# A change to a kernel

A Trainium2 kernel in raw Bass. Each change is traced through the code before it is run; then its result is given, and at the end why.

## The inputs

From the reference program:

~~~python
kernel_name = 'mk_gps_d1_gnn_r32_d4ed6f'
~~~

The reference program's inputs, by name, type and shape:

~~~text
x: float32 [3125, 256]
src: int32 [50000]
dst: int32 [50000]
L0_gnn_Wq: float32 [256, 256]
L0_gnn_bq: float32 [256]
L0_gnn_Wk: float32 [256, 256]
L0_gnn_bk: float32 [256]
L0_gnn_Wv: float32 [256, 256]
L0_gnn_bv: float32 [256]
L0_gnn_Wskip: float32 [256, 256]
L0_gnn_bskip: float32 [256]
L0_gnn_gamma: float32 [256]
L0_gnn_beta: float32 [256]
L0_mix_Wq: float32 [4, 256, 256]
L0_mix_Wk: float32 [4, 256, 256]
L0_mix_Wv: float32 [4, 256, 256]
L0_mix_Wo: float32 [4, 256, 256]
L0_mix_bo: float32 [4, 256]
L0_mix_ln1_g: float32 [4, 256]
L0_mix_ln1_b: float32 [4, 256]
L0_mix_W1: float32 [4, 256, 1024]
L0_mix_b1: float32 [4, 1024]
L0_mix_W2: float32 [4, 1024, 256]
L0_mix_b2: float32 [4, 256]
L0_mix_ln2_g: float32 [4, 256]
L0_mix_ln2_b: float32 [4, 256]
L0_ffn_attention_mask: float32 [8, 1, 1, 128]
L0_ffn_wr: float32 [256, 1]
L0_ffn_br: float32 [1]
L0_ffn_w1: float32 [256, 1024]
L0_ffn_b1: float32 [1024]
L0_ffn_w2: float32 [1024, 256]
L0_ffn_b2: float32 [256]
~~~

## The kernel

This version passes the check below. Parts that the changes do not touch are left out, as marked.

~~~python
import concourse.bass as bass
from concourse import mybir
from contextlib import ExitStack
F32 = mybir.dt.float32
I32 = mybir.dt.int32
ALU = mybir.AluOpType
ACT = mybir.ActivationFunctionType
AX = mybir.AxisListType
N, E, HID, HEADS, LAYERS, FF = 3125, 50000, 256, 8, 4, 1024
DH = HID // HEADS
P = 125
NT = N // P
G = 5
NG = NT // G
C = HID // 128
KC = FF // 128
EPP = E // P
T = 5
NB = EPP // T
VW = DH + 1
AW = HEADS * VW
TW = AW + HEADS
W7 = T + 2
KVW = HID + AW
HEAD_ROWS = N
SKIP = 8000
BIG = 1e30
EPS = 1e-5
GNN_SCALE = float(DH) ** -0.5
MIX_SCALE = float(DH) ** -0.25
CONSTS = 4 + 4
KEPT = max(1, int(0.5 * N)) - 1
RSQRT_SEED = float(0x5F3759DF)
class Order:
    def __init__(self, engine, sem):
        self.engine, self.sem, self.base, self.n = engine, sem, 0, 0
    def mark(self, instruction):
        self.n += 1
        instruction.then_inc(self.sem, 1)
        return self.n
    def need(self, n):
        self.engine.wait_ge(self.sem, self.base + n)
    def link(self, instruction):
        self.need(self.mark(instruction))
def gps_kernel(nc, A, out):
    ctx = ExitStack()
    with ctx:
        def sb(name, shape, dt=F32):
            return ctx.enter_context(nc.sbuf_tensor(name, shape, dt))
        def sem(name):
            return ctx.enter_context(nc.semaphore(name))
        def dram(name, shape):
            return nc.dram_tensor(name, shape, F32, kind="Internal").ap()
        kv_tab = dram("kv_tab", [N, KVW])
        q_tab = dram("q_tab", [N, HID])
        run_tab = dram("run_tab", [N + P, TW])
        skip_d = dram("skip_d", [N, HID])
        xn_d = dram("xn_d", [N, HID])
        w_d = dram("w_d", [NT, P])
        xm = sb("xm", [P, NT, HID])
# ... lines 61 to 65 left out
        KV = sb("KV", [P, 2, T, KVW])
        QWB = sb("QWB", [P, N])
        ring = QWB[:, 0:G * HID].rearrange("p (j f) -> p j f", j=G)
        Q = QWB[:, 0:2 * T * HID].rearrange("p (k t f) -> p k t f", k=2, t=T)
        S = sb("S", [P, 2, T, TW])
# ... lines 71 to 74 left out
        P7 = sb("P7", [P, HEADS * W7 + 1])
        src_i = sb("src_i", [P, EPP], I32)
        dst_i = sb("dst_i", [P, EPP], I32)
        sct_i = sb("sct_i", [P, EPP], I32)
        same = sb("same", [P, EPP])
        idx = sb("idx", [P, 2, 3, T], I32)
        xh = sb("xh", [P, G, HID])
        dst_f = xh[:, :, :].rearrange("p j f -> p (j f)")[:, 0:EPP]
        goal = xh[:, :, :].rearrange("p j f -> p (j f)")[:, EPP:2 * EPP]
        ends = sb("ends", [P, 2])
        hT = sb("hT", [128, G, C, P])
        ek = xh
# ... lines 87 to 105 left out
        ident = sb("ident", [128, 128])
        ones = sb("ones", [128, 128])
        zeros = sb("zeros", [128, 129])
        iota_tile = sb("iota_tile", [P, NT])
        head_row = sb("head_row", [P, 1])
        bst = sb("bst", [P, G, 6])
        mv = sb("mv", [P, NT, 2])
        mvs = sb("mvs", [P, G, 2])
# ... lines 114 to 125 left out
        BD = sb("BD", [128, C, 128])
        BDT = sb("BDT", [128, C, 128])
        dg = BDT
        hd = sb("hd", [P, TW])
# ... lines 130 to 137 left out
        wcol = s40[:, 0:NT]
        wrow = kmx_b[0:NT, 0:P]
        cnt = BDT[0:P, :, :].rearrange("p c n -> p (c n)")[:, 0:3 * NT].rearrange("p (s n) -> p s n", s=3)
        LW = TW + 3 * HID
        fl = KV[:, :, :, :].rearrange("p a t f -> p (a t f)")[:, 0:G * LW].rearrange("p (j f) -> p j f", j=G)
        junk = KV[:, :, :, :].rearrange("p a t f -> p (a t f)")[:, 0:N]
        bank = [ctx.enter_context(nc.psum_tensor(f"bank{i}", [128, 512], F32)) for i in range(8)]
        def psT(j):
            return bank[j % 2][:, 0:C * P].rearrange("p (c n) -> p c n", c=C)
        def psQ(j):
            return bank[2 + j % 2][0:P, 0:HID]
        def psKV(j):
            return bank[4 + j % 2][0:P, :]
        def psQK(j):
            return bank[2 + j % 2][0:P, :]
        def psVS(j):
            return bank[4 + j % 2][0:P, :]
        def psY(j):
            return bank[6 + j % 2][0:P, 0:HID]
        def psH(j, half):
            return bank[2 + 2 * (j % 2) + half][:, 0:4 * P].rearrange("p (k n) -> p k n", k=4)
        def psC(c):
            return bank[2 + c][:, 0:129]
        def psB(j):
            return bank[2 + j % 2][0:P, 0:AW]
        psX, psM = bank[7], bank[4]
        s_x, s_idx, s_wg, s_const = sem("x_loaded"), sem("edges_loaded"), sem("gnn_weights_loaded"), sem("constants_loaded")
        s_wqkv, s_wo, s_w1, s_w2 = sem("wqkv_loaded"), sem("wo_loaded"), sem("w1_loaded"), sem("w2_loaded")
        s_vec = sem("last_vectors_loaded")
        gn = sem("made_constants")
        waited = sem("waited")
        xh_ready, pt_done, hT_ready = sem("xh_ready"), sem("transposed_plus_5"), sem("hT_ready_plus_2")
        xh_copied = sem("xh_copied_plus_1")
        gp_done, gp_free, gp_stored = sem("gnn_products_done"), sem("gnn_products_read_plus_2"), sem("gnn_rows_stored_plus_1")
        mix_start, tab_init = sem("value_ones_set"), sem("run_table_cleared")
        e_prep, e_gath, e_used, e_logit, e_exp, e_state, e_scat, e_idx = (
            sem("edge_tables_ready"), [sem(f"gathered{k}") for k in range(2)], sem("gather_buffer_used_plus_2"),
            sem("logits_ready"), sem("weights_ready"), sem("sums_ready"), [sem(f"scattered{k}_plus_16") for k in range(2)],
# ... lines 176 to 180 left out
        ctx_done, bd_ok, bdt, bdt_ok, m_done, m_ok = (sem("context_done_plus_1"), sem("context_scaled"), sem("context_transposed"),
                                                      sem("contextT_read"), sem("M_done"), sem("M_read_plus_1"))
        at_done, at_free = sem("attention_done"), sem("attention_read_plus_2")
        h_done, hg_ok, y_done, y_free = sem("hidden_done"), sem("gelu_done_plus_1"), sem("ffn_done"), sem("ffn_read_plus_2")
        hd_in, hd_used = sem("first_runs_loaded"), sem("boundary_ready")
        b_t, b_k, b_m, b_f, b_d, b_e = sem("keys_transposed"), sem("keys_ready"), sem("maxima_found"), sem("maxima_transposed"), sem("factor_logits_ready"), sem("factors_ready")
        f_in = [sem(f"rows_loaded{j}") for j in range(G)]
        f_used, oh_ok, oh_ps, oh_free = sem("rows_used_plus_1"), sem("onehots_ready"), sem("boundary_sums_plus_1"), sem("boundary_sums_read_plus_2")
        f_pre, f_gelu, f_xmx, x1_ok = sem("gnn_out_ready"), sem("gnn_gelu_done"), sem("residuals_added"), sem("x1_ready")
        w_ok, w_t, w_row, w_st, w_b = sem("w_ready"), sem("w_transposed"), sem("w_row_ready"), sem("w_stored"), sem("w_spread")
        f_y, o_ok, o_st = sem("ffn_rows_ready"), sem("out_ready"), sem("out_stored")
        dve_order, act_order, pool_order = sem("dve_order"), sem("act_order"), sem("pool_order")
        x_v = A["x"].rearrange("(n p) f -> p n f", p=P)
        out_v = out.rearrange("(n p) f -> p n f", p=P)
        kv_v = kv_tab.rearrange("(n p) f -> p n f", p=P)
        q_v = q_tab.rearrange("(n p) f -> p n f", p=P)
        skip_v = skip_d.rearrange("(n p) f -> p n f", p=P)
        xn_v = xn_d.rearrange("(n p) f -> p n f", p=P)
        run_v = run_tab.rearrange("(n p) f -> p n f", p=P)
        def row(v):
            return v.rearrange("(a n) -> a n", a=1)
        PER_LAYER = 3 * NT
        def w_a(L, i):
            return L * PER_LAYER + i + NT
        def w_c1(L, i):
            return L * PER_LAYER + i + 2 * NT
        def w_c2(L, i):
            return L * PER_LAYER + i + 3 * NT
        def w_f(i):
            return i + NT + LAYERS * PER_LAYER
        def settle(engine):
            engine.sem_inc(waited, 1)
        block = ctx.enter_context(nc.Block())
        @block.sync
        def _(sp):
            sp.dma_start(xm[:, :, :], x_v).then_inc(s_x, 16)
            for i, w in enumerate(("L0_gnn_Wq", "L0_gnn_Wk", "L0_gnn_Wv", "L0_gnn_Wskip")):
                sp.dma_start(w_big[:, :, i * HID:(i + 1) * HID], A[w].rearrange("(c k) n -> k c n", k=128)).then_inc(s_wg, 16)
            for i, b in enumerate(("L0_gnn_bq", "L0_gnn_bk", "L0_gnn_bv", "L0_gnn_bskip")):
                sp.dma_start(gnn_b[:, i * HID:(i + 1) * HID], row(A[b]).to_broadcast([P, HID])).then_inc(s_wg, 16)
            sp.dma_start(src_i[:, :], A["src"].rearrange("(p t) -> p t", p=P)).then_inc(s_idx, 16)
            sp.dma_start(dst_i[:, :], A["dst"].rearrange("(p t) -> p t", p=P)).then_inc(s_idx, 16)
            for t, (g_, b_) in ((ln1, ("L0_mix_ln1_g", "L0_mix_ln1_b")), (ln2, ("L0_mix_ln2_g", "L0_mix_ln2_b"))):
                for i, v in enumerate((g_, b_)):
                    sp.dma_start(t[:, i, :, :], A[v].rearrange("l (c k) -> k l c", k=128), allow_slow_non_contiguous=True).then_inc(s_const, 16)
            sp.dma_start(b1_mix[:, :, :], A["L0_mix_b1"].rearrange("l (c k) -> k l c", k=128), allow_slow_non_contiguous=True).then_inc(s_const, 16)
            sp.dma_start(b1_ffn[:, :], A["L0_ffn_b1"].rearrange("(c k) -> k c", k=128), allow_slow_non_contiguous=True).then_inc(s_const, 16)
            sp.dma_start(b2_row[:, :], row(A["L0_ffn_b2"])).then_inc(s_const, 16)
            sp.dma_start(br_b[:, :], row(A["L0_ffn_br"]).to_broadcast([P, 1])).then_inc(s_const, 16)
            sp.wait_ge(gn, 4)
            sp.dma_start(run_v, hd[:, :].unsqueeze(1).to_broadcast([P, NT + 1, TW])).then_inc(tab_init, 16)
            with sp.Fori(0, NG) as g:
                sp.wait_ge(gp_free, g * G + G + 2)
                settle(sp)
# ... lines 235 to 254 left out
            for i, v in enumerate(("L0_gnn_gamma", "L0_gnn_beta")):
                sp.dma_start(vecs[:, i, :], row(A[v]).to_broadcast([P, HID])).then_inc(s_vec, 16)
            sp.dma_start(vecs[:, 2, :], A["L0_ffn_wr"].rearrange("n a -> a n").to_broadcast([P, HID])).then_inc(s_vec, 16)
            for k in range(2):
                sp.wait_ge(e_scat[k], 16 + 16 * T * (NB // 2))
            sp.dma_start(hd[:, :], run_tab[HEAD_ROWS:HEAD_ROWS + P, :]).then_inc(hd_in, 16)
            sp.wait_ge(e_state, NB)
            sp.wait_ge(y_free, LAYERS * NT + 2)
            sp.dma_start(w_big[:, :, :], A["L0_ffn_w1"].rearrange("(c k) n -> k c n", k=128)).then_inc(s_w1, 16)
            sp.dma_start(w_down[:, :, :], A["L0_ffn_w2"].rearrange("(c k) n -> k c n", k=128)).then_inc(s_w2, 16)
            with sp.Fori(0, NG) as g:
                for j in range(G):
                    i = g * G + j
                    sp.wait_ge(f_used, g * G + 1)
                    sp.dma_start(fl[:, j:j + 1, 0:TW], run_v[:, bass.ds(i, 1), :]).then_inc(f_in[j], 16)
                    sp.dma_start(fl[:, j:j + 1, TW:TW + HID], skip_v[:, bass.ds(i, 1), :]).then_inc(f_in[j], 16)
                    sp.dma_start(fl[:, j:j + 1, TW + HID:TW + 2 * HID], xn_v[:, bass.ds(i, 1), :]).then_inc(f_in[j], 16)
                    sp.dma_start(fl[:, j:j + 1, TW + 2 * HID:LW], x_v[:, bass.ds(i, 1), :]).then_inc(f_in[j], 16)
# ... lines 273 to 281 left out
        def _(gp):
# ... lines 283 to 287 left out
            gp.memset(hd[:, AW:TW], -BIG).then_inc(gn, 1)
            gp.wait_ge(gn, 4)
            gp.iota(iota_tile[:, :], pattern=[[P, NT]], base=0, channel_multiplier=0, allow_small_or_imprecise_dtypes=True).then_inc(gn, 1)
            gp.iota(head_row[:, :], pattern=[[0, 1]], base=HEAD_ROWS, channel_multiplier=1, allow_small_or_imprecise_dtypes=True).then_inc(gn, 1)
            gp.affine_select(out=ident[:, :], in_=ident[:, :], compare_op=ALU.not_equal, fill=1.0, base=0,
                             pattern=[[-1, 128]], channel_multiplier=1).then_inc(gn, 1)
            def gather(b, k):
                gp.wait_ge(e_used, b + 1)
                order.mark(gp.tensor_copy(idx[:, k, 0, :], src_i[:, bass.ds(b * T, T)]))
                order.link(gp.tensor_copy(idx[:, k, 1, :], dst_i[:, bass.ds(b * T, T)]))
                settle(gp)
                for t in range(T):
                    gp.indirect_dma_start(out=KV[:, k, t, :], out_offset=None, in_=kv_tab,
                                          in_offset=bass.IndirectOffsetOnAxis(ap=idx[:, k, 0, t:t + 1], axis=0)).then_inc(e_gath[k], 16)
                    gp.indirect_dma_start(out=Q[:, k, t, :], out_offset=None, in_=q_tab,
                                          in_offset=bass.IndirectOffsetOnAxis(ap=idx[:, k, 1, t:t + 1], axis=0)).then_inc(e_gath[k], 16)
            def scatter(b, turn, k):
                gp.wait_ge(e_scat[k], turn * 16 * T + 16)
                order.link(gp.tensor_copy(idx[:, k, 2, :], sct_i[:, bass.ds(b * T, T)]))
                gp.wait_ge(e_state, b + 1)
                settle(gp)
                for t in range(T):
                    gp.indirect_dma_start(out=run_tab, out_offset=bass.IndirectOffsetOnAxis(ap=idx[:, k, 2, t:t + 1], axis=0),
                                          in_=S[:, k, t, :], in_offset=None, bounds_check=N + P - 1, oob_is_err=False).then_inc(e_scat[k], 16)
            gp.wait_ge(e_prep, 1)
            gp.wait_ge(gp_stored, 5 * 16 * NG + 1)
            gp.wait_ge(tab_init, 16)
            for k in range(2):
                gp.indirect_dma_start(out=run_tab, out_offset=bass.IndirectOffsetOnAxis(ap=sct_i[:, EPP - 1:EPP], axis=0),
                                      in_=S[:, k, 0, :], in_offset=None, bounds_check=N + P - 1, oob_is_err=False).then_inc(e_scat[k], 16)
            gather(0, 0)
            gather(1, 1)
            scatter(0, 0, 0)
            PER = 2 * 3
            start = order.n
            with gp.Fori(0, NB // 2 - 1) as r:
                order.base, order.n = start + r * PER, 0
                gather(2 * r + 2, 0)
                scatter(2 * r + 1, r, 1)
                gather(2 * r + 3, 1)
                scatter(2 * r + 2, r + 1, 0)
                assert order.n == PER
            order.base, order.n = 0, start + (NB // 2 - 1) * PER
            scatter(NB - 1, NB // 2 - 1, 1)
            gp.wait_ge(s_vec, 3 * 16)
            gp.wait_ge(y_free, LAYERS * NT + 2)
            gp.iota(iota_row[:, :], pattern=[[1, P]], base=0, channel_multiplier=0, allow_small_or_imprecise_dtypes=True).then_inc(gn, 1)
            gp.affine_select(out=lower[:, :], in_=ones[0:P, 0:P], compare_op=ALU.is_gt, fill=0.0, base=0,
                             pattern=[[-1, P]], channel_multiplier=1).then_inc(gn, 1)
            base = order.n
            with gp.Fori(0, NG) as g:
                order.base, order.n = base + g * G, 0
                for j in range(G):
                    xr = fl[:, j, TW + 2 * HID:LW]
                    gp.wait_ge(f_in[j], g * 64 + 64)
                    order.link(gp.tensor_tensor(xr, xr, xm[:, g * G + j, :], ALU.add))
                    gp.tensor_tensor(xr, xr, vecs[:, 1, :], ALU.add).then_inc(f_xmx, 1)
                assert order.n == G
        @block.vector
        def _(v):
            order = Order(v, dve_order)
            link, mark, need = order.link, order.mark, order.need
            total = [0]
            def enter(register, per):
                order.base, order.n = total[0] + register * per, 0
            def leave(turns, per):
                assert order.n == per, (order.n, per)
                total[0] += turns * per
                order.base, order.n = 0, total[0]
            def straight():
                total[0] = order.n
            def inv_std(n0, n):
                a, y, t = nr_v[:, 0:n], nr_i[:, 0:n].bitcast(F32), nr_t[:, 0:n]
                link(nc.vector.tensor_scalar(a, mv[:, bass.ds(n0, n), 1], EPS, None, ALU.add))
                link(nc.vector.tensor_scalar(nr_i[:, 0:n], nr_v[:, 0:n].bitcast(I32), -0.5, RSQRT_SEED, ALU.mult, ALU.add))
                for step in range(3):
                    link(nc.vector.tensor_tensor(t, y, y, ALU.mult))
                    link(nc.vector.tensor_tensor(t, t, a, ALU.mult))
                    link(nc.vector.tensor_scalar(t, t, -0.5, 1.5, ALU.mult, ALU.add))
                    link(nc.vector.tensor_tensor(rstd[:, bass.ds(n0, n)] if step == 2 else y, y, t, ALU.mult))
            INV = 14
            v.sem_inc(pt_done, G)
            for s in (xh_copied, gp_stored, hg_ok, ctx_done, m_ok, oh_ps, f_used):
                v.sem_inc(s, 1)
            v.sem_inc(hT_ready, 2)
            v.sem_inc(gp_free, 2)
# ... lines 374 to 378 left out
            v.sem_inc(at_free, 2)
            v.sem_inc(y_free, 2)
            v.sem_inc(oh_free, 2)
            v.wait_ge(s_idx, 32)
            v.wait_ge(gn, 7)
            link(nc.vector.tensor_copy(dst_f[:, :], dst_i[:, :]))
            mark(nc.vector.memset(same[:, 0:1], 0.0))
            link(nc.vector.tensor_tensor(same[:, 1:EPP], dst_f[:, 1:EPP], dst_f[:, 0:EPP - 1], ALU.is_equal))
            link(nc.vector.tensor_scalar(goal[:, :], dst_f[:, :], -1.0, head_row[:, 0:1], ALU.mult, ALU.add))
            link(nc.vector.scalar_tensor_tensor(out=goal[:, :], in0=dst_f[:, :], scalar=dst_f[:, 0:1], in1=goal[:, :],
                                                op0=ALU.is_equal, op1=ALU.mult))
            link(nc.vector.tensor_tensor(goal[:, :], goal[:, :], dst_f[:, :], ALU.add))
            link(nc.vector.scalar_tensor_tensor(out=goal[:, 0:EPP - 1], in0=same[:, 1:EPP], scalar=float(SKIP), in1=goal[:, 0:EPP - 1],
                                                op0=ALU.mult, op1=ALU.add))
            link(nc.vector.memset(goal[:, EPP - 1:EPP], float(SKIP)))
            link(nc.vector.tensor_copy(sct_i[:, :], goal[:, :]))
            mark(nc.vector.tensor_copy(ends[:, 0:1], dst_f[:, 0:1]))
            link(nc.vector.tensor_copy(ends[:, 1:2], dst_f[:, EPP - 1:EPP]))
            mark(nc.vector.memset(P7[:, :], -BIG))
            mark(nc.vector.memset(L7[:, :, :], -BIG))
            mark(nc.vector.memset(M7[:, :, :], -BIG))
            mark(nc.vector.memset(S[:, :, :, :], 0.0))
            mark(nc.vector.memset(BD[:, :, :], 0.0))
            mark(nc.vector.tensor_scalar(key_tile[:, 0, :], iota_tile[:, :], -1.0, ends[:, 0:1], ALU.mult, ALU.add))
            mark(nc.vector.tensor_scalar(key_tile[:, 1, :], iota_tile[:, :], -1.0, ends[:, 1:2], ALU.mult, ALU.add))
            link(nc.vector.memset(vgnn[:, :, :, DH:VW], 1.0))
            v.sem_inc(e_prep, 1)
            straight()
            v.wait_ge(s_x, 16)
            def aggregate(g):
                settle(v)
                for j in range(G):
                    n = mark(nc.vector.bn_aggr(mvs[:, j, :], bst[:, j, :]))
                need(n)
                settle(v)
                link(nc.vector.tensor_copy(mv[:, bass.ds(g * G, G), :], mvs[:, :, :]))
            def stats(g):
                for j in range(G):
                    n = mark(nc.vector.bn_stats(bst[:, j, :], xm[:, g * G + j, :]))
                need(n)
                aggregate(g)
            with v.Fori(0, NG) as g:
                enter(g, 2 * G + 1)
                stats(g)
            leave(NG, 2 * G + 1)
            inv_std(0, NT)
            straight()
            v.wait_ge(s_wg, 8 * 16)
            with v.Fori(0, NG) as g:
                for j in range(G):
                    i = g * G + j
                    v.wait_ge(pt_done, i + 1)
                    v.wait_ge(xh_copied, g * G + 1)
                    nc.vector.tensor_scalar(xh[:, j, :], xm[:, i, :], mv[:, i, 0:1], rstd[:, bass.ds(i, 1)],
                                            ALU.subtract, ALU.mult).then_inc(xh_ready, 1)
                v.wait_ge(gp_stored, g * 5 * 16 + 1)
                for j in range(G):
                    i = g * G + j
                    v.wait_ge(gp_done, i + 1)
                    nc.vector.tensor_tensor(qe[:, i, :], psQK(j)[:, 0:HID], gnn_b[:, 0:HID], ALU.add)
                    nc.vector.tensor_tensor(kst[:, i, :], psQK(j)[:, HID:2 * HID], gnn_b[:, HID:2 * HID], ALU.add)
                    nc.vector.tensor_tensor(vgnn[:, i, :, 0:DH], psVS(j)[:, 0:HID].rearrange("p (h d) -> p h d", d=DH),
                                            gnn_b[:, 2 * HID:3 * HID].rearrange("p (h d) -> p h d", d=DH), ALU.add)
                    nc.vector.tensor_tensor(ring[:, j, :], psVS(j)[:, HID:2 * HID], gnn_b[:, 3 * HID:4 * HID], ALU.add).then_inc(gp_free, 1)
            v.wait_ge(xh_ready, NT)
            mark(nc.vector.memset(mv[:, :, 0], 0.0))
            link(nc.vector.tensor_tensor(mv[:, :, 1], mv[:, :, 1], rstd[:, :], ALU.mult))
            link(nc.vector.tensor_tensor(mv[:, :, 1], mv[:, :, 1], rstd[:, :], ALU.mult))
            straight()
            def seven(t):
                return t.rearrange("p (h w) -> p h w", h=HEADS)
# ... lines 450 to 462 left out
                nc.vector.tensor_tensor(E7[:, k, :], L7[:, k, :], M7[:, k, :], ALU.subtract).then_inc(e_logit, 1)
            def edge_sums(b, turn, k):
                prev = 1 - k
                v.wait_ge(e_scat[k], turn * 16 * T + 16)
                v.wait_ge(e_exp, b + 1)
                w = seven(E7[:, k, :])
                mark(nc.vector.tensor_tensor(seven(carried[:, :]), seven(S[:, prev, T - 1, 0:AW]),
                                             w[:, :, 0:1].to_broadcast([P, HEADS, VW]), ALU.mult))
                mark(nc.vector.tensor_copy(S[:, k, :, AW:TW], seven(M7[:, k, :])[:, :, 1:1 + T].rearrange("p h t -> p t h")))
                n = mark(nc.vector.tensor_tensor(S[:, k, :, 0:AW].rearrange("p t (h w) -> p t h w", h=HEADS),
                                             KV[:, k, :, HID:KVW].rearrange("p t (h w) -> p t h w", h=HEADS),
                                             w[:, :, 1:1 + T].rearrange("p h t -> p t h").unsqueeze(3).to_broadcast([P, T, HEADS, VW]), ALU.mult))
                need(n)
                v.sem_inc(e_used, 1)
                for t in range(T):
                    before = carried[:, :] if t == 0 else S[:, k, t - 1, 0:AW]
                    ins = nc.vector.scalar_tensor_tensor(out=S[:, k, t, 0:AW], in0=before, scalar=same[:, bass.ds(b * T + t, 1)],
                                                         in1=S[:, k, t, 0:AW], op0=ALU.mult, op1=ALU.add)
                    link(ins)
                v.sem_inc(e_state, 1)
            EDGE = 9 + T
            def edge_steps(turn):
                b = 2 * turn
                edge_logits(b, turn, 0)
                yield
                edge_sums(b, turn, 0)
                edge_logits(b + 1, turn, 1)
                yield
                edge_sums(b + 1, turn, 1)
                yield
# ... lines 493 to 527 left out
            LA = 2 * G + 2 * EDGE
            assert NB == LAYERS * 2 * NG * 2
            with v.Fori(0, LAYERS) as L:
                LAYER = (14 + 1) + NG * LA + 4 + 12 + NG * (3 + 2 * G) + 14 + NG * (1 + 3 * G + 2 * EDGE)
                lbase = total[0] + L * LAYER
                used = [0]
                def part(register, per):
                    order.base, order.n = lbase + used[0] + register * per, 0
                def end_part(turns, per):
                    assert order.n == per, (order.n, per)
                    used[0] += turns * per
# ... lines 539 to 583 left out
                PER = 3 + 2 * G
# ... lines 585 to 601 left out
                PER = 1 + 3 * G + 2 * EDGE
# ... lines 603 to 650 left out
            straight()
            v.wait_ge(s_vec, 3 * 16)
            v.wait_ge(s_const, 16 * CONSTS)
            v.wait_ge(gn, 9)
            per_group = 17 * G + 2 + 2 * INV
            with v.Fori(0, NG) as g:
                enter(g, per_group)
# ... lines 658 to 665 left out
                for j in range(G):
                    i = g * G + j
                    rows = fl[:, j, 0:AW].rearrange("p (h w) -> p h w", h=HEADS)
                    gn_out = fl[:, j, 0:HID]
                    v.wait_ge(f_in[j], g * 64 + 64)
                    v.wait_ge(oh_ps, i + 2)
                    link(nc.vector.tensor_tensor(fl[:, j, 0:AW], fl[:, j, 0:AW], psB(j), ALU.add))
                    v.sem_inc(oh_free, 1)
# ... lines 674 to 734 left out
            def turned(w, j, gain, shift):
                act.wait_ge(pt_done, w + 1 + G)
                if gain is None:
                    nc.scalar.activation(hT[:, j, :, :], psT(j), ACT.Copy).then_inc(hT_ready, 1)
                else:
                    nc.scalar.activation(hT[:, j, 0, :], psT(j)[:, 0, :], ACT.Identity, scale=gain[0], bias=shift[0])
                    nc.scalar.activation(hT[:, j, 1, :], psT(j)[:, 1, :], ACT.Identity, scale=gain[1], bias=shift[1]).then_inc(hT_ready, 1)
# ... lines 742 to 747 left out
            def edge_weights(turn, k):
                act.wait_ge(e_logit, 2 * turn + k + 1)
                nc.scalar.activation(E7[:, k, :], E7[:, k, :], ACT.Exp, scale=GNN_SCALE).then_inc(e_exp, 1)
# ... lines 751 to 803 left out
                def copied(i, j):
                    act.wait_ge(pt_done, w_f(i) + 1)
                    nc.scalar.activation(xh[:, j, :], kst[:, i, :], ACT.Copy).then_inc(xh_ready, 1)
# ... lines 807 to 823 left out
        def _(pe):
            mm = nc.tensor.matmul
            def room(sem, n, j):
                pe.wait_ge(sem, n + 1 + (j == 0))
            def turn(w, j):
                pe.wait_ge(xh_ready, w + 1)
                room(hT_ready, w, j)
                for c in range(C):
                    ins = nc.tensor.transpose(psT(j)[:, c, :], xh[:, j, c * 128:(c + 1) * 128], ident[0:P, 0:P])
                ins.then_inc(pt_done, 1)
            def ffn_up(base, i, j):
                for half in range(2):
                    for k in range(4):
                        for c in range(C):
                            ins = mm(psH(j, half)[:, k, :], w_big[:, c, (4 * half + k) * 128:(4 * half + k + 1) * 128], hT[:, j, c, :],
                                     start=(c == 0), stop=(c == C - 1))
                    ins.then_inc(h_done, 1)
            def ffn_down(free, y0, h0, i, j, bias):
                room(free, y0 + i, j)
                if bias:
                    mm(psY(j), ones[0:1, 0:P], b2_row[0:1, :], start=True, stop=False)
                for half in range(2):
                    pe.wait_ge(hg_ok, h0 + i * 2 + half + 2)
                    for k in range(4 * half, 4 * half + 4):
                        ins = mm(psY(j), hg[:, j % 2, k, :], w_down[:, k, :], start=(k == 0 and not bias), stop=(k == KC - 1))
                ins.then_inc(y_done, 1)
            pe.wait_ge(gn, 7)
            pe.wait_ge(s_wg, 8 * 16)
            with pe.Fori(0, NG) as g:
                turn(g * G, 0)
# ... lines 854 to 963 left out
INS = ["x", "src", "dst", "L0_gnn_Wq", "L0_gnn_bq", "L0_gnn_Wk", "L0_gnn_bk", "L0_gnn_Wv", "L0_gnn_bv", "L0_gnn_Wskip", "L0_gnn_bskip",
# ... lines 965 to 967 left out
def kernel(**inputs):
# ... lines 969 to 973 left out
    for name in INS:
        a = np.ascontiguousarray(inputs[name])
        arrays["in_" + name] = a
        aps[name] = nc.dram_tensor("in_" + name, a.shape, mybir.dt.from_np(a.dtype), kind="ExternalInput").ap()
    out = nc.dram_tensor("out", [N, HID], F32, kind="ExternalOutput").ap()
# ... lines 979 to 982 left out
~~~

## The check

Each version is built for the chip and then run in the instruction-level simulator with its race detector on. The run must end, and the outputs must be finite and agree with the reference within bounds. A version can fail by a data race, a semaphore race, a deadlock, NaN or inf, wrong values, a read of memory that it has not written, or a refusal by the build. The simulator fills memory that was never written with NaN and refuses most reads of bytes that still belong to an earlier tile.

## Change 1, to the kernel above

~~~diff
--- before.py
+++ after.py
@@ -22,8 +22,7 @@
 TW = AW + HEADS
 W7 = T + 2
 KVW = HID + AW
-HEAD_ROWS = N
-SKIP = 8000
+NO_RUN = E
 BIG = 1e30
 EPS = 1e-5
 GNN_SCALE = float(DH) ** -0.5
@@ -53,7 +52,8 @@
             return nc.dram_tensor(name, shape, F32, kind="Internal").ap()
         kv_tab = dram("kv_tab", [N, KVW])
         q_tab = dram("q_tab", [N, HID])
-        run_tab = dram("run_tab", [N + P, TW])
+        log = dram("log", [E + 2, TW])
+        dst_tab = dram("dst_tab", [P, EPP])
         skip_d = dram("skip_d", [N, HID])
         xn_d = dram("xn_d", [N, HID])
         w_d = dram("w_d", [NT, P])
@@ -75,12 +75,20 @@
         P7 = sb("P7", [P, HEADS * W7 + 1])
         src_i = sb("src_i", [P, EPP], I32)
         dst_i = sb("dst_i", [P, EPP], I32)
-        sct_i = sb("sct_i", [P, EPP], I32)
+        part_ring = sb("part_ring", [P, G], I32)
+        part_i = sb("part_i", [P, NT], I32)
+        end_i = sb("end_i", [P, NT + 1], I32)
+        node = sb("node", [P, NT])
+        part_f = sb("part_f", [P, NT])
+        firsts = sb("firsts", [P, NT])
+        upto = sb("upto", [P, NT])
+        own = sb("own", [P, NT])
+        end_f = sb("end_f", [P, NT + 1])
+        run1 = sb("run1", [P, 1])
         same = sb("same", [P, EPP])
-        idx = sb("idx", [P, 2, 3, T], I32)
+        idx = sb("idx", [P, 2, 2, T], I32)
         xh = sb("xh", [P, G, HID])
         dst_f = xh[:, :, :].rearrange("p j f -> p (j f)")[:, 0:EPP]
-        goal = xh[:, :, :].rearrange("p j f -> p (j f)")[:, EPP:2 * EPP]
         ends = sb("ends", [P, 2])
         hT = sb("hT", [128, G, C, P])
         ek = xh
@@ -107,7 +115,7 @@
         ones = sb("ones", [128, 128])
         zeros = sb("zeros", [128, 129])
         iota_tile = sb("iota_tile", [P, NT])
-        head_row = sb("head_row", [P, 1])
+        part_base = sb("part_base", [P, 1])
         bst = sb("bst", [P, G, 6])
         mv = sb("mv", [P, NT, 2])
         mvs = sb("mvs", [P, G, 2])
@@ -138,6 +146,11 @@
         wcol = s40[:, 0:NT]
         wrow = kmx_b[0:NT, 0:P]
         cnt = BDT[0:P, :, :].rearrange("p c n -> p (c n)")[:, 0:3 * NT].rearrange("p (s n) -> p s n", s=3)
+        kv_flat = KV[:, :, :, :].rearrange("p a t f -> p (a t f)")
+        first_row = QWB[:, G * HID:G * HID + P]
+        compared = kv_flat[:, 0:N].rearrange("p (n q) -> p n q", n=NT)
+        dst_rows = kv_flat[:, 0:G * EPP].rearrange("p (j t) -> p j t", j=G)
+        dst_junk = kv_flat[:, G * EPP:(G + 1) * EPP]
         LW = TW + 3 * HID
         fl = KV[:, :, :, :].rearrange("p a t f -> p (a t f)")[:, 0:G * LW].rearrange("p (j f) -> p j f", j=G)
         junk = KV[:, :, :, :].rearrange("p a t f -> p (a t f)")[:, 0:N]
@@ -161,7 +174,7 @@
         def psB(j):
             return bank[2 + j % 2][0:P, 0:AW]
         psX, psM = bank[7], bank[4]
-        s_x, s_idx, s_wg, s_const = sem("x_loaded"), sem("edges_loaded"), sem("gnn_weights_loaded"), sem("constants_loaded")
+        s_x, s_dst, s_idx, s_wg, s_const = [sem(f"x_loaded{g}") for g in range(NG)], sem("destinations_loaded"), sem("sources_loaded"), sem("gnn_weights_loaded"), sem("constants_loaded")
         s_wqkv, s_wo, s_w1, s_w2 = sem("wqkv_loaded"), sem("wo_loaded"), sem("w1_loaded"), sem("w2_loaded")
         s_vec = sem("last_vectors_loaded")
         gn = sem("made_constants")
@@ -169,7 +182,9 @@
         xh_ready, pt_done, hT_ready = sem("xh_ready"), sem("transposed_plus_5"), sem("hT_ready_plus_2")
         xh_copied = sem("xh_copied_plus_1")
         gp_done, gp_free, gp_stored = sem("gnn_products_done"), sem("gnn_products_read_plus_2"), sem("gnn_rows_stored_plus_1")
-        mix_start, tab_init = sem("value_ones_set"), sem("run_table_cleared")
+        mix_start = sem("value_ones_set")
+        d_f, d_st, d_b, d_row = sem("destinations_ready"), sem("destinations_stored"), sem("firsts_spread"), sem("node_partitions_ready")
+        d_in, d_used, d_ok = [sem(f"destinations_gathered{j}") for j in range(G)], sem("destinations_used_plus_1"), sem("run_ends_ready")
         e_prep, e_gath, e_used, e_logit, e_exp, e_state, e_scat, e_idx = (
             sem("edge_tables_ready"), [sem(f"gathered{k}") for k in range(2)], sem("gather_buffer_used_plus_2"),
             sem("logits_ready"), sem("weights_ready"), sem("sums_ready"), [sem(f"scattered{k}_plus_16") for k in range(2)],
@@ -184,7 +199,7 @@
         h_done, hg_ok, y_done, y_free = sem("hidden_done"), sem("gelu_done_plus_1"), sem("ffn_done"), sem("ffn_read_plus_2")
         hd_in, hd_used = sem("first_runs_loaded"), sem("boundary_ready")
         b_t, b_k, b_m, b_f, b_d, b_e = sem("keys_transposed"), sem("keys_ready"), sem("maxima_found"), sem("maxima_transposed"), sem("factor_logits_ready"), sem("factors_ready")
-        f_in = [sem(f"rows_loaded{j}") for j in range(G)]
+        f_in, f_run = [sem(f"rows_loaded{j}") for j in range(G)], [sem(f"runs_gathered{j}") for j in range(G)]
         f_used, oh_ok, oh_ps, oh_free = sem("rows_used_plus_1"), sem("onehots_ready"), sem("boundary_sums_plus_1"), sem("boundary_sums_read_plus_2")
         f_pre, f_gelu, f_xmx, x1_ok = sem("gnn_out_ready"), sem("gnn_gelu_done"), sem("residuals_added"), sem("x1_ready")
         w_ok, w_t, w_row, w_st, w_b = sem("w_ready"), sem("w_transposed"), sem("w_row_ready"), sem("w_stored"), sem("w_spread")
@@ -196,7 +211,7 @@
         q_v = q_tab.rearrange("(n p) f -> p n f", p=P)
         skip_v = skip_d.rearrange("(n p) f -> p n f", p=P)
         xn_v = xn_d.rearrange("(n p) f -> p n f", p=P)
-        run_v = run_tab.rearrange("(n p) f -> p n f", p=P)
+        log_v = log[0:E, :].rearrange("(p t) f -> p t f", p=P)
         def row(v):
             return v.rearrange("(a n) -> a n", a=1)
         PER_LAYER = 3 * NT
@@ -213,13 +228,16 @@
         block = ctx.enter_context(nc.Block())
         @block.sync
         def _(sp):
-            sp.dma_start(xm[:, :, :], x_v).then_inc(s_x, 16)
+            sp.dma_start(dst_i[:, :], A["dst"].rearrange("(p t) -> p t", p=P)).then_inc(s_dst, 16)
+            for g in range(NG):
+                sp.dma_start(xm[:, g * G:(g + 1) * G, :], x_v[:, g * G:(g + 1) * G, :]).then_inc(s_x[g], 16)
             for i, w in enumerate(("L0_gnn_Wq", "L0_gnn_Wk", "L0_gnn_Wv", "L0_gnn_Wskip")):
                 sp.dma_start(w_big[:, :, i * HID:(i + 1) * HID], A[w].rearrange("(c k) n -> k c n", k=128)).then_inc(s_wg, 16)
             for i, b in enumerate(("L0_gnn_bq", "L0_gnn_bk", "L0_gnn_bv", "L0_gnn_bskip")):
                 sp.dma_start(gnn_b[:, i * HID:(i + 1) * HID], row(A[b]).to_broadcast([P, HID])).then_inc(s_wg, 16)
             sp.dma_start(src_i[:, :], A["src"].rearrange("(p t) -> p t", p=P)).then_inc(s_idx, 16)
-            sp.dma_start(dst_i[:, :], A["dst"].rearrange("(p t) -> p t", p=P)).then_inc(s_idx, 16)
+            sp.wait_ge(d_f, 1)
+            sp.dma_start(dst_tab, dst_f[:, :]).then_inc(d_st, 16)
             for t, (g_, b_) in ((ln1, ("L0_mix_ln1_g", "L0_mix_ln1_b")), (ln2, ("L0_mix_ln2_g", "L0_mix_ln2_b"))):
                 for i, v in enumerate((g_, b_)):
                     sp.dma_start(t[:, i, :, :], A[v].rearrange("l (c k) -> k l c", k=128), allow_slow_non_contiguous=True).then_inc(s_const, 16)
@@ -227,8 +245,6 @@
             sp.dma_start(b1_ffn[:, :], A["L0_ffn_b1"].rearrange("(c k) -> k c", k=128), allow_slow_non_contiguous=True).then_inc(s_const, 16)
             sp.dma_start(b2_row[:, :], row(A["L0_ffn_b2"])).then_inc(s_const, 16)
             sp.dma_start(br_b[:, :], row(A["L0_ffn_br"]).to_broadcast([P, 1])).then_inc(s_const, 16)
-            sp.wait_ge(gn, 4)
-            sp.dma_start(run_v, hd[:, :].unsqueeze(1).to_broadcast([P, NT + 1, TW])).then_inc(tab_init, 16)
             with sp.Fori(0, NG) as g:
                 sp.wait_ge(gp_free, g * G + G + 2)
                 settle(sp)
@@ -255,9 +271,6 @@
             for i, v in enumerate(("L0_gnn_gamma", "L0_gnn_beta")):
                 sp.dma_start(vecs[:, i, :], row(A[v]).to_broadcast([P, HID])).then_inc(s_vec, 16)
             sp.dma_start(vecs[:, 2, :], A["L0_ffn_wr"].rearrange("n a -> a n").to_broadcast([P, HID])).then_inc(s_vec, 16)
-            for k in range(2):
-                sp.wait_ge(e_scat[k], 16 + 16 * T * (NB // 2))
-            sp.dma_start(hd[:, :], run_tab[HEAD_ROWS:HEAD_ROWS + P, :]).then_inc(hd_in, 16)
             sp.wait_ge(e_state, NB)
             sp.wait_ge(y_free, LAYERS * NT + 2)
             sp.dma_start(w_big[:, :, :], A["L0_ffn_w1"].rearrange("(c k) n -> k c n", k=128)).then_inc(s_w1, 16)
@@ -266,7 +279,6 @@
                 for j in range(G):
                     i = g * G + j
                     sp.wait_ge(f_used, g * G + 1)
-                    sp.dma_start(fl[:, j:j + 1, 0:TW], run_v[:, bass.ds(i, 1), :]).then_inc(f_in[j], 16)
                     sp.dma_start(fl[:, j:j + 1, TW:TW + HID], skip_v[:, bass.ds(i, 1), :]).then_inc(f_in[j], 16)
                     sp.dma_start(fl[:, j:j + 1, TW + HID:TW + 2 * HID], xn_v[:, bass.ds(i, 1), :]).then_inc(f_in[j], 16)
                     sp.dma_start(fl[:, j:j + 1, TW + 2 * HID:LW], x_v[:, bass.ds(i, 1), :]).then_inc(f_in[j], 16)
@@ -288,7 +300,8 @@
             gp.memset(hd[:, AW:TW], -BIG).then_inc(gn, 1)
             gp.wait_ge(gn, 4)
             gp.iota(iota_tile[:, :], pattern=[[P, NT]], base=0, channel_multiplier=0, allow_small_or_imprecise_dtypes=True).then_inc(gn, 1)
-            gp.iota(head_row[:, :], pattern=[[0, 1]], base=HEAD_ROWS, channel_multiplier=1, allow_small_or_imprecise_dtypes=True).then_inc(gn, 1)
+            gp.iota(part_base[:, :], pattern=[[0, 1]], base=0, channel_multiplier=EPP, allow_small_or_imprecise_dtypes=True).then_inc(gn, 1)
+            gp.iota(node[:, :], pattern=[[P, NT]], base=0, channel_multiplier=1, allow_small_or_imprecise_dtypes=True).then_inc(gn, 1)
             gp.affine_select(out=ident[:, :], in_=ident[:, :], compare_op=ALU.not_equal, fill=1.0, base=0,
                              pattern=[[-1, 128]], channel_multiplier=1).then_inc(gn, 1)
             def gather(b, k):
@@ -301,34 +314,47 @@
                                           in_offset=bass.IndirectOffsetOnAxis(ap=idx[:, k, 0, t:t + 1], axis=0)).then_inc(e_gath[k], 16)
                     gp.indirect_dma_start(out=Q[:, k, t, :], out_offset=None, in_=q_tab,
                                           in_offset=bass.IndirectOffsetOnAxis(ap=idx[:, k, 1, t:t + 1], axis=0)).then_inc(e_gath[k], 16)
-            def scatter(b, turn, k):
-                gp.wait_ge(e_scat[k], turn * 16 * T + 16)
-                order.link(gp.tensor_copy(idx[:, k, 2, :], sct_i[:, bass.ds(b * T, T)]))
+            def store(b, k):
                 gp.wait_ge(e_state, b + 1)
                 settle(gp)
-                for t in range(T):
-                    gp.indirect_dma_start(out=run_tab, out_offset=bass.IndirectOffsetOnAxis(ap=idx[:, k, 2, t:t + 1], axis=0),
-                                          in_=S[:, k, t, :], in_offset=None, bounds_check=N + P - 1, oob_is_err=False).then_inc(e_scat[k], 16)
+                gp.dma_start(log_v[:, bass.ds(b * T, T), :], S[:, k, :, :]).then_inc(e_scat[k], 16)
+            gp.wait_ge(d_st, 16)
+            gp.wait_ge(d_row, 1)
+            with gp.Fori(0, NG) as g:
+                gp.wait_ge(d_used, g + 1)
+                settle(gp)
+                order.base, order.n = g, 0
+                order.link(gp.tensor_copy(part_ring[:, :], part_i[:, bass.ds(g * G, G)]))
+                settle(gp)
+                for j in range(G):
+                    gp.indirect_dma_start(out=dst_rows[:, j, :], out_offset=None, in_=dst_tab,
+                                          in_offset=bass.IndirectOffsetOnAxis(ap=part_ring[:, j:j + 1], axis=0)).then_inc(d_in[j], 16)
+            order.base, order.n = 0, NG
+            for k in range(2):
+                gp.dma_start(log[E + k:E + k + 1, :], hd[k:k + 1, :]).then_inc(e_scat[k], 16)
             gp.wait_ge(e_prep, 1)
             gp.wait_ge(gp_stored, 5 * 16 * NG + 1)
-            gp.wait_ge(tab_init, 16)
-            for k in range(2):
-                gp.indirect_dma_start(out=run_tab, out_offset=bass.IndirectOffsetOnAxis(ap=sct_i[:, EPP - 1:EPP], axis=0),
-                                      in_=S[:, k, 0, :], in_offset=None, bounds_check=N + P - 1, oob_is_err=False).then_inc(e_scat[k], 16)
+            gp.wait_ge(d_ok, 1)
+            gp.wait_ge(s_idx, 16)
             gather(0, 0)
             gather(1, 1)
-            scatter(0, 0, 0)
-            PER = 2 * 3
+            store(0, 0)
+            PER = 2 * 2
             start = order.n
             with gp.Fori(0, NB // 2 - 1) as r:
                 order.base, order.n = start + r * PER, 0
                 gather(2 * r + 2, 0)
-                scatter(2 * r + 1, r, 1)
+                store(2 * r + 1, 1)
                 gather(2 * r + 3, 1)
-                scatter(2 * r + 2, r + 1, 0)
+                store(2 * r + 2, 0)
                 assert order.n == PER
             order.base, order.n = 0, start + (NB // 2 - 1) * PER
-            scatter(NB - 1, NB // 2 - 1, 1)
+            store(NB - 1, 1)
+            for k in range(2):
+                gp.wait_ge(e_scat[k], 16 + 16 * (NB // 2))
+            gp.wait_ge(e_state, NB)
+            gp.indirect_dma_start(out=hd[:, :], out_offset=None, in_=log,
+                                  in_offset=bass.IndirectOffsetOnAxis(ap=end_i[:, NT:NT + 1], axis=0)).then_inc(hd_in, 16)
             gp.wait_ge(s_vec, 3 * 16)
             gp.wait_ge(y_free, LAYERS * NT + 2)
             gp.iota(iota_row[:, :], pattern=[[1, P]], base=0, channel_multiplier=0, allow_small_or_imprecise_dtypes=True).then_inc(gn, 1)
@@ -336,13 +362,20 @@
                              pattern=[[-1, P]], channel_multiplier=1).then_inc(gn, 1)
             base = order.n
             with gp.Fori(0, NG) as g:
-                order.base, order.n = base + g * G, 0
+                order.base, order.n = base + g * (G + 1), 0
+                gp.wait_ge(f_used, g * G + 1)
+                settle(gp)
+                order.link(gp.tensor_copy(part_ring[:, :], end_i[:, bass.ds(g * G, G)]))
+                settle(gp)
+                for j in range(G):
+                    gp.indirect_dma_start(out=fl[:, j, 0:TW], out_offset=None, in_=log,
+                                          in_offset=bass.IndirectOffsetOnAxis(ap=part_ring[:, j:j + 1], axis=0)).then_inc(f_run[j], 16)
                 for j in range(G):
                     xr = fl[:, j, TW + 2 * HID:LW]
-                    gp.wait_ge(f_in[j], g * 64 + 64)
+                    gp.wait_ge(f_in[j], g * 48 + 48)
                     order.link(gp.tensor_tensor(xr, xr, xm[:, g * G + j, :], ALU.add))
                     gp.tensor_tensor(xr, xr, vecs[:, 1, :], ALU.add).then_inc(f_xmx, 1)
-                assert order.n == G
+                assert order.n == G + 1
         @block.vector
         def _(v):
             order = Order(v, dve_order)
@@ -367,7 +400,7 @@
                     link(nc.vector.tensor_tensor(rstd[:, bass.ds(n0, n)] if step == 2 else y, y, t, ALU.mult))
             INV = 14
             v.sem_inc(pt_done, G)
-            for s in (xh_copied, gp_stored, hg_ok, ctx_done, m_ok, oh_ps, f_used):
+            for s in (xh_copied, gp_stored, hg_ok, ctx_done, m_ok, oh_ps, f_used, d_used):
                 v.sem_inc(s, 1)
             v.sem_inc(hT_ready, 2)
             v.sem_inc(gp_free, 2)
@@ -379,21 +412,14 @@
             v.sem_inc(at_free, 2)
             v.sem_inc(y_free, 2)
             v.sem_inc(oh_free, 2)
-            v.wait_ge(s_idx, 32)
-            v.wait_ge(gn, 7)
+            v.wait_ge(s_dst, 16)
+            v.wait_ge(gn, 8)
             link(nc.vector.tensor_copy(dst_f[:, :], dst_i[:, :]))
             mark(nc.vector.memset(same[:, 0:1], 0.0))
             link(nc.vector.tensor_tensor(same[:, 1:EPP], dst_f[:, 1:EPP], dst_f[:, 0:EPP - 1], ALU.is_equal))
-            link(nc.vector.tensor_scalar(goal[:, :], dst_f[:, :], -1.0, head_row[:, 0:1], ALU.mult, ALU.add))
-            link(nc.vector.scalar_tensor_tensor(out=goal[:, :], in0=dst_f[:, :], scalar=dst_f[:, 0:1], in1=goal[:, :],
-                                                op0=ALU.is_equal, op1=ALU.mult))
-            link(nc.vector.tensor_tensor(goal[:, :], goal[:, :], dst_f[:, :], ALU.add))
-            link(nc.vector.scalar_tensor_tensor(out=goal[:, 0:EPP - 1], in0=same[:, 1:EPP], scalar=float(SKIP), in1=goal[:, 0:EPP - 1],
-                                                op0=ALU.mult, op1=ALU.add))
-            link(nc.vector.memset(goal[:, EPP - 1:EPP], float(SKIP)))
-            link(nc.vector.tensor_copy(sct_i[:, :], goal[:, :]))
             mark(nc.vector.tensor_copy(ends[:, 0:1], dst_f[:, 0:1]))
             link(nc.vector.tensor_copy(ends[:, 1:2], dst_f[:, EPP - 1:EPP]))
+            v.sem_inc(d_f, 1)
             mark(nc.vector.memset(P7[:, :], -BIG))
             mark(nc.vector.memset(L7[:, :, :], -BIG))
             mark(nc.vector.memset(M7[:, :, :], -BIG))
@@ -403,8 +429,21 @@
             mark(nc.vector.tensor_scalar(key_tile[:, 1, :], iota_tile[:, :], -1.0, ends[:, 1:2], ALU.mult, ALU.add))
             link(nc.vector.memset(vgnn[:, :, :, DH:VW], 1.0))
             v.sem_inc(e_prep, 1)
+            link(nc.vector.tensor_scalar(dst_junk[:, :], dst_f[:, :], ends[:, 0:1], 0.0, ALU.is_equal, ALU.add, accum_out=run1[:, 0:1]))
+            link(nc.vector.tensor_scalar(end_f[:, NT:NT + 1], run1[:, :], part_base[:, 0:1], -1.0 - NO_RUN, ALU.add, ALU.add))
+            link(nc.vector.scalar_tensor_tensor(out=end_f[:, NT:NT + 1], in0=run1[:, :], scalar=EPP - 0.5, in1=end_f[:, NT:NT + 1],
+                                                op0=ALU.is_lt, op1=ALU.mult))
+            v.wait_ge(d_b, 1)
+            link(nc.vector.tensor_copy(first_row[:, :], psX[0:P, 0:P]))
+            for t, op in ((part_f, ALU.is_le), (firsts, ALU.is_equal)):
+                link(nc.vector.tensor_tensor(compared[:, :, :], first_row[:, :].unsqueeze(1).to_broadcast([P, NT, P]),
+                                             node[:, :].unsqueeze(2).to_broadcast([P, NT, P]), op))
+                link(nc.vector.tensor_reduce(out=t[:, :], in_=compared[:, :, :], axis=AX.X, op=ALU.add))
+            link(nc.vector.tensor_scalar(part_f[:, :], part_f[:, :], -1.0, None, ALU.add))
+            link(nc.vector.tensor_scalar(upto[:, :], part_f[:, :], 0.0, None, ALU.max))
+            link(nc.vector.tensor_copy(part_i[:, :], upto[:, :]))
+            v.sem_inc(d_row, 1)
             straight()
-            v.wait_ge(s_x, 16)
             def aggregate(g):
                 settle(v)
                 for j in range(G):
@@ -417,20 +456,29 @@
                     n = mark(nc.vector.bn_stats(bst[:, j, :], xm[:, g * G + j, :]))
                 need(n)
                 aggregate(g)
-            with v.Fori(0, NG) as g:
-                enter(g, 2 * G + 1)
+            for g in range(NG):
+                v.wait_ge(s_x[g], 16)
                 stats(g)
-            leave(NG, 2 * G + 1)
             inv_std(0, NT)
             straight()
             v.wait_ge(s_wg, 8 * 16)
+            v.wait_ge(d_st, 16)
             with v.Fori(0, NG) as g:
+                enter(g, 2 * G)
                 for j in range(G):
                     i = g * G + j
                     v.wait_ge(pt_done, i + 1)
                     v.wait_ge(xh_copied, g * G + 1)
                     nc.vector.tensor_scalar(xh[:, j, :], xm[:, i, :], mv[:, i, 0:1], rstd[:, bass.ds(i, 1)],
                                             ALU.subtract, ALU.mult).then_inc(xh_ready, 1)
+                for j in range(G):
+                    i = g * G + j
+                    v.wait_ge(d_in[j], g * 16 + 16)
+                    settle(v)
+                    for t, op in ((upto, ALU.is_le), (own, ALU.is_equal)):
+                        link(nc.vector.tensor_scalar(dst_junk[:, :], dst_rows[:, j, :], node[:, bass.ds(i, 1)], 0.0, op, ALU.add,
+                                                     accum_out=t[:, bass.ds(i, 1)]))
+                v.sem_inc(d_used, 1)
                 v.wait_ge(gp_stored, g * 5 * 16 + 1)
                 for j in range(G):
                     i = g * G + j
@@ -440,6 +488,14 @@
                     nc.vector.tensor_tensor(vgnn[:, i, :, 0:DH], psVS(j)[:, 0:HID].rearrange("p (h d) -> p h d", d=DH),
                                             gnn_b[:, 2 * HID:3 * HID].rearrange("p (h d) -> p h d", d=DH), ALU.add)
                     nc.vector.tensor_tensor(ring[:, j, :], psVS(j)[:, HID:2 * HID], gnn_b[:, 3 * HID:4 * HID], ALU.add).then_inc(gp_free, 1)
+            leave(NG, 2 * G)
+            link(nc.vector.tensor_scalar(part_f[:, :], part_f[:, :], float(EPP), -1.0 - NO_RUN, ALU.mult, ALU.add))
+            link(nc.vector.tensor_tensor(end_f[:, 0:NT], part_f[:, :], upto[:, :], ALU.add))
+            for t, op in ((own, ALU.is_gt), (firsts, ALU.is_lt)):
+                link(nc.vector.scalar_tensor_tensor(out=end_f[:, 0:NT], in0=t[:, :], scalar=0.5, in1=end_f[:, 0:NT], op0=op, op1=ALU.mult))
+            link(nc.vector.tensor_scalar(end_f[:, :], end_f[:, :], float(NO_RUN), None, ALU.add))
+            link(nc.vector.tensor_copy(end_i[:, :], end_f[:, :]))
+            v.sem_inc(d_ok, 1)
             v.wait_ge(xh_ready, NT)
             mark(nc.vector.memset(mv[:, :, 0], 0.0))
             link(nc.vector.tensor_tensor(mv[:, :, 1], mv[:, :, 1], rstd[:, :], ALU.mult))
@@ -463,7 +519,7 @@
                 nc.vector.tensor_tensor(E7[:, k, :], L7[:, k, :], M7[:, k, :], ALU.subtract).then_inc(e_logit, 1)
             def edge_sums(b, turn, k):
                 prev = 1 - k
-                v.wait_ge(e_scat[k], turn * 16 * T + 16)
+                v.wait_ge(e_scat[k], turn * 16 + 16)
                 v.wait_ge(e_exp, b + 1)
                 w = seven(E7[:, k, :])
                 mark(nc.vector.tensor_tensor(seven(carried[:, :]), seven(S[:, prev, T - 1, 0:AW]),
@@ -651,7 +707,7 @@
             straight()
             v.wait_ge(s_vec, 3 * 16)
             v.wait_ge(s_const, 16 * CONSTS)
-            v.wait_ge(gn, 9)
+            v.wait_ge(gn, 10)
             per_group = 17 * G + 2 + 2 * INV
             with v.Fori(0, NG) as g:
                 enter(g, per_group)
@@ -667,7 +723,8 @@
                     i = g * G + j
                     rows = fl[:, j, 0:AW].rearrange("p (h w) -> p h w", h=HEADS)
                     gn_out = fl[:, j, 0:HID]
-                    v.wait_ge(f_in[j], g * 64 + 64)
+                    v.wait_ge(f_in[j], g * 48 + 48)
+                    v.wait_ge(f_run[j], g * 16 + 16)
                     v.wait_ge(oh_ps, i + 2)
                     link(nc.vector.tensor_tensor(fl[:, j, 0:AW], fl[:, j, 0:AW], psB(j), ALU.add))
                     v.sem_inc(oh_free, 1)
@@ -847,7 +904,9 @@
                     for k in range(4 * half, 4 * half + 4):
                         ins = mm(psY(j), hg[:, j % 2, k, :], w_down[:, k, :], start=(k == 0 and not bias), stop=(k == KC - 1))
                 ins.then_inc(y_done, 1)
-            pe.wait_ge(gn, 7)
+            pe.wait_ge(gn, 8)
+            pe.wait_ge(d_f, 1)
+            mm(psX[0:P, 0:P], ends[:, 0:1].to_broadcast([P, P]), ident[0:P, 0:P], start=True, stop=True).then_inc(d_b, 1)
             pe.wait_ge(s_wg, 8 * 16)
             with pe.Fori(0, NG) as g:
                 turn(g * G, 0)
~~~

### Trace

1. The diff, in order.
- Constants: `NO_RUN = E` replaces `HEAD_ROWS` and `SKIP`.
- DRAM: `log` [50002, 272] and `dst_tab` [125, 400] replace `run_tab`.
- SBUF: `sct_i` (1600 B) goes; small index and count tiles arrive (under 900 B); `idx` shrinks.
- Aliases: `first_row` in `QWB`; `compared`, `dst_rows`, `dst_junk` in `KV`.
- Semaphores: `s_x` split in 5; `s_dst`, `d_*`, `f_run` added; `tab_init` gone.
- Sync: `dst_i` first, store to `dst_tab`, table clear and `hd`/run loads removed.
- GpSimd: one more iota, gather of `dst_rows`, `store` for `scatter`, gathers of `hd` and `fl[:, j, 0:TW]`.
- Vector: run-end arithmetic, unrolled stats, counts inside the GNN loop.
- PE: one matmul into `psX`.

2. Space. 1600 + 40 B leave, about 850 B come, so SBUF shrinks. `KV` has 2\*5\*520 = 5200 columns; `compared` uses 3125, `dst_junk` 2000 to 2400. `first_row` is columns 1280 to 1405 of `QWB`, beyond `ring` (0 to 1280). About 20 semaphores are added; the printed names stay well below 256.

3. `gn`. The old total was 7 before the late pair, then 9. The `node` iota makes 8 and 10. `v.wait_ge(gn, 8)`, `pe.wait_ge(gn, 8)` and `v.wait_ge(gn, 10)` follow. GpSimd's own `gp.wait_ge(gn, 4)` is unchanged; any further wait on `gn` would be in left-out lines.

4. Is `dst_f`, an alias of `xh`, overwritten while the DMA reads it? `d_f` is raised after a `link` that covers `dst_f` and `ends`. Sync waits for it and stores with `d_st` += 16. Vector runs `v.wait_ge(d_st, 16)` before its first `xh` write. Closed. GpSimd also waits for `d_st` before gathering from `dst_tab`.

5. The matmul: `ends[:, 0:1].to_broadcast([P, P])` is stationary, 125x125, with `ident` moving. out[m, n] = sum over k of ends[k]\*ident[k, n] = ends[n], so every partition gets the row of first destinations. It fills 125 columns of bank 7, one bank, fp32, `start=True`. Vector waits for `d_b` and links its copy. Later users of bank 7 on PE follow `xh_ready`, which vector raises after that copy. No overlap in bank 7.

6. `compared` and `dst_rows` share bytes. The compares, reduces and the `part_i` copy are all linked before `d_row`; GpSimd waits for `d_row` before any gather. The earlier `dst_junk` write is linked before `compared` is written.

7. Gather ring. `d_used` starts at 1. g = 0 needs 1; g = 1 needs 2, raised after both linked counts of each of the five j; g = 4 needs 5. Thus `part_ring` and `dst_rows` are rewritten only after vector saw `d_in[j]` at g\*16+16. One DMA at a time uses each `d_in[j]`, so the Trainium skill's DMA page warning about two flights sharing a count ("Why a DMA increments its semaphore by 16") does not bite. No cycle: GpSimd needs only the previous turn, and vector at turn g needs only its gather and the older GNN chain.

8. Order counts. GpSimd loop: base g, one link, wait g+1; afterwards n = 5. Two gathers give 9 = `start`; each edge turn marks 4 = `PER`; 39 turns give 165. The last loop uses 6 per turn, equal to `G + 1`. Vector: 2 links for each of 5 j = 2\*G, matching `leave(NG, 2 * G)`. The unrolled `stats` keeps counting with base 0 until `straight()`. `bst` is rewritten only after `aggregate` has waited.

9. `e_scat`. The initial DMAs from `hd` give 16 each. `edge_sums` at turn 0 needs 16, turn 1 needs 32 (one store), turn 39 needs 640. The store for block b waits for `e_state` b+1, which follows that wait, so no count can be met by a later store. Stores per k: k=0 has 1+39, k=1 has 39+1. The final wait is 16+640 = 656, exactly the total. It orders all `log` writes, and the read of `hd`, before the `hd` gather.

10. Is every gathered `log` row written? Blocks 0 to 79 cover all 400 positions of each partition, so rows 0 to 49999; `hd` fills E and E+1 with 0 and -BIG. `NO_RUN` = 50000 is in range.

11. Head runs. end = run1 + 400p - 1 - E, zeroed when run1 is 400, then +E. The old code skipped position 399 too, so a partition filled by one run gets the blank row in both. `(run1 < 399.5)` matches.

12. Node runs. `part_f` = (count of firsts <= node) - 1. Row = 400\*part + upto - 1, masked by own > 0.5 and firsts < 0.5. A node below all firsts has part -1, gathers partition 0, own = 0, and is masked. All integers stay below 2^24, so fp32 is exact.

13. Question: a last run that ends at position 399 and does not continue. The old code wrote `float(SKIP)` there, so the table stayed blank and the boundary sum supplied it. Now own > 0 and firsts = 0, so row 400\*part+399 is gathered, and `fl + psB(j)` holds this run twice. This occurs at least for the final partition when its last node is not its first.

14. Does that double count alter values? Such a node has all its edges in that one run, since a continuing one would be the first of the next partition and be masked. Both terms are the same `S` row, one scaled by a positive per-head factor. Value columns and the denominator column of ones (`vgnn[..., DH:VW]` = 1.0) scale together, so the normalised ratio per head is unchanged up to rounding. The division itself is in left-out lines; the stored 1.0 column and the absence of any rescale in the printed addition point that way. Step 13's suspicion leaves the output intact on that basis.

15. Final loop. GpSimd waits `f_used` g\*5+1, copies indices with a link, and gathers into columns 0:272 while Sync fills 272 onward. `f_in` now counts 3 DMAs, 48; both printed waits use 48, and vector adds `f_run[j]` at g\*16+16. `part_ring` reuse follows `f_used`, which follows `f_run`. At g = 0, GpSimd has passed `e_state` NB and `y_free`, the same gates as Sync, before touching `KV` bytes.

16. `gather` reads `src_i` after `s_idx` 16 and `dst_i` after `d_row`, itself after `s_dst`. KV and Q are overwritten only after `d_ok`, raised after all counts. `end_i` is complete at `d_ok`.

17. Legality. `accum_out` with op1 add over fp32 sums at most 400 ones. The output column is register-indexed; the Trainium skill does not say that is barred. DMAs by GpSimd touch only SBUF and DRAM, and the PSUM read is by vector.

18. Weighing. No race, cycle or unwritten read was found. The riskiest item is the doubled tail run, which closes through the ones column normalising both terms; the riskiest access is the `log` gather, closed by `gp.wait_ge(e_scat[k], 16 + 16 * (NB // 2))`. The forecast is a pass, with remaining doubt in the unseen normalisation and waits.

Verdict before the run: it passes the check (chance of passing: 82 in 100).

### Result

The version passed the check.

## Why change 1 passed

A near version failed with a data race:

~~~text
RaceCondition: Single-core race (core 0)
WRITE(xh) without proper synchronization with prior op READ(xh) that updates destinations_stored to 16, but this WRITE only waited on destinations_stored >= 0. The prior op is SDMA packets on HWDGE queue of SP (qSPDynamicHW) engines 0,1,2,3,4 (#15 on engine 0).
Prior Instruction I-68 :  SP DMACopy wait:S[destinations_ready]>=1 out=[dt.float32@dst_tab_set:[[400, 125], [1, 400]]] in=[dt.float32@xh_set:[[1280, 125], [1, 400]]] queue=qSPDynamicHW mode=Copy oob_is_err=True cce_op=AluOpType.bypass single_packet=False ant_dge_precooked=True  update:S[destinations_stored]+=16
[cut]
~~~

From that version to this one:

~~~diff
--- before.py
+++ after.py
@@ -463,4 +463,5 @@
             straight()
             v.wait_ge(s_wg, 8 * 16)
+            v.wait_ge(d_st, 16)
             with v.Fori(0, NG) as g:
                 enter(g, 2 * G)
~~~

`dst_f` is not a buffer of its own: it is the first 400 columns of each `xh` row. The change makes Sync read it with `sp.dma_start(dst_tab, dst_f[:, :]).then_inc(d_st, 16)`, while Vector later fills `xh[:, j, :]` with normalised rows. Columns 0 to 399 belong to j = 0 and j = 1. `d_f` orders only Vector's production before the DMA; it says nothing about when the DMA has finished reading. `v.wait_ge(d_st, 16)`, placed before the Vector loop, closes that side.

The near version lacks only this line. Its message names the earlier operation, I-68: a Sync DMACopy from `xh_set` `[[1280, 125], [1, 400]]` to `dst_tab_set`, adding 16 to `destinations_stored`. The racing WRITE(xh) had waited for `destinations_stored` >= 0. The message as printed does not name the writer; it is likely the `tensor_scalar` into `xh[:, j, :]`. GpSimd's own `gp.wait_ge(d_st, 16)` did not protect it, since the first `xh` writes in the loop wait only for `pt_done` and `xh_copied`, both pre-incremented.

The deciding rule comes from the message and from the Trainium skill's DMA page: the full increment of 16 is the proof that a DMA is done. That this race would corrupt data on a chip is not run.

The trace in hindsight. The forecast was right. Step 4 decided it: it found the alias and closed it with `v.wait_ge(d_st, 16)`, exactly the line the near version lacks. Recounted: new tiles 832 B; `start` 9, then 9 + 39\*4 = 165; `e_scat` 16 + 640 = 656; `gn` 8, then 10. Step 18 ranked the `log` gather and the doubled run above the risk that the near version shows.

Steps 13 and 14 rest partly on left-out lines, the boundary sum and the division; the pass shows values within bounds, not that the doubled run cancels for every input. Step 10 takes the zero fill of `hd` from left-out lines. The pass also settles the doubts about unseen `gn` waits and register-indexed `accum_out` for the build and simulator.

To carry over. When a change adds a DMA that reads an alias of a reused buffer, check that the next writer of the underlying buffer is ordered after that DMA has finished reading, as by a wait for its full completion count; the semaphore that let the DMA start, or a wait on another engine that does not gate the writer, does not order it.
